# A change to a kernel

A Trainium2 kernel in raw Bass. Each change is traced through the code before it is run; then its result is given, and at the end why.

## The inputs

The reference program's inputs, by name, type and shape:

~~~text
L0_attn_x: float32 [4, 1024, 128]
L0_attn_Wz0: float32 [128, 128]
L0_attn_bz0: float32 [128]
L0_attn_Wh0: float32 [128, 128]
L0_attn_bh0: float32 [128]
L0_attn_Wz1: float32 [128, 128]
L0_attn_bz1: float32 [128]
L0_attn_Wh1: float32 [128, 128]
L0_attn_bh1: float32 [128]
L0_ffn_slot_init: float32 [64, 128]
L0_ffn_w1: float32 [256, 64]
L0_ffn_b1: float32 [64]
L0_ffn_w2: float32 [64, 64]
L0_ffn_b2: float32 [64]
L0_ffn_tau: float32 [1]
L0_ffn_Wih: float32 [384, 128]
L0_ffn_Whh: float32 [384, 128]
L0_ffn_bih: float32 [384]
L0_ffn_bhh: float32 [384]
L0_ffn_wq: float32 [128, 32]
L0_ffn_bq: float32 [32]
L0_ffn_wk: float32 [128, 32]
L0_ffn_bk: float32 [32]
L0_ffn_wv: float32 [128, 128]
L0_ffn_bv: float32 [128]
L0_ffn_ln_g: float32 [128]
L0_ffn_ln_b: float32 [128]
L0_ffn_wvp: float32 [128, 128]
L0_ffn_bvp: float32 [128]
L0_ffn_wo: float32 [128, 128]
L0_ffn_bo: float32 [128]
L1_attn_Wq: float32 [128, 128]
L1_attn_bq: float32 [128]
L1_attn_Wk: float32 [128, 128]
L1_attn_bk: float32 [128]
L1_attn_Wv: float32 [128, 128]
L1_attn_bv: float32 [128]
L1_attn_Wo: float32 [128, 128]
L1_attn_bo: float32 [128]
L1_attn_sample_idx: int32 [35]
L1_ffn_gate_w: float32 [2, 128]
L1_ffn_w1: float32 [2, 128, 512]
L1_ffn_b1: float32 [2, 512]
L1_ffn_w2: float32 [2, 512, 128]
L1_ffn_b2: float32 [2, 128]
L1_ffn_sw1: float32 [128, 512]
L1_ffn_sb1: float32 [512]
L1_ffn_sw2: float32 [512, 128]
L1_ffn_sb2: float32 [128]
L2_attn_Wq: float32 [128, 1024]
L2_attn_bq: float32 [1024]
L2_attn_Wk: float32 [128, 1024]
L2_attn_bk: float32 [1024]
L2_attn_Wv: float32 [128, 1024]
L2_attn_bv: float32 [1024]
L2_attn_Wo: float32 [1024, 128]
L2_attn_bo: float32 [128]
L2_ffn_router_w: float32 [8, 128]
L2_ffn_w13: float32 [8, 128, 512]
L2_ffn_w2: float32 [8, 256, 128]
L3_attn_norm_w: float32 [128]
L3_attn_skip_w: float32 [256, 128]
L3_attn_in_w: float32 [256, 128]
L3_attn_conv_w: float32 [256, 1, 4]
L3_attn_conv_b: float32 [256]
L3_attn_wd1: float32 [64, 256]
L3_attn_wd2: float32 [256, 64]
L3_attn_wd2_b: float32 [256]
L3_attn_wb: float32 [16, 256]
L3_attn_wc: float32 [16, 256]
L3_attn_A_log: float32 [256, 16]
L3_attn_W_D: float32 [256]
L3_attn_out_w: float32 [128, 256]
L3_ffn_Wr: float32 [128, 8]
L3_ffn_br: float32 [8]
L3_ffn_W1: float32 [8, 128, 512]
L3_ffn_b1: float32 [8, 512]
L3_ffn_W2: float32 [8, 512, 128]
L3_ffn_b2: float32 [8, 128]
~~~

## The kernel

This version passes the check below. Parts that the changes do not touch are left out, as marked.

~~~python
import numpy as np
import concourse.bass as bass
from concourse import mybir
from contextlib import ExitStack
F32 = mybir.dt.float32
FR = mybir.dt.float32r
I32 = mybir.dt.int32
ALU = mybir.AluOpType
ACT = mybir.ActivationFunctionType
AX = mybir.AxisListType.X
FILL = -3.0e38
NB, L, D = 4, 1024, 128
T = NB * L
NT = T // 128
CH = 512
NCH = T // CH
GROUPS = [
# ... lines 18 to 38 left out
LAST = 8
def place():
    off, at, spans = 0, {}, []
# ... lines 42 to 65 left out
class Sig:
    def __init__(self, lent, keys):
        self.sem, first = lent
        self.keys, self.n = list(keys), 0
        self.place = {k: first + j + 1 for j, k in enumerate(self.keys)}
        assert len(self.place) == len(self.keys), "an event twice"
        lent[1] += len(self.keys)
    def __call__(self, key):
        assert self.keys[self.n] == key, (self.keys[self.n], key)
        self.n += 1
        return self.sem, 1
    def at(self, key):
        return self.sem, self.place[key]
# ... lines 79 to 81 left out
    def wait_ge(self, sem, n):
        if n > self.passed.get(id(sem), 0):
            self.eng.wait_ge(sem, n)
            self.passed[id(sem)] = n
class Arena:
    def __init__(self, mem, memr, size, at=0):
        self.mem, self.memr, self.size, self.o = mem, memr, size, at
    def __call__(self, cols, rows=128, dt=F32):
        assert self.o + cols <= self.size, ("arena", self.o + cols, self.size)
        v = (self.memr if dt == FR else self.mem)[0:rows, self.o:self.o + cols]
        self.o += cols
        return v.bitcast(dt) if dt == I32 else v
def g3(ap, n):
    return ap.rearrange("p (n k) -> p n k", n=n)
def spread(ap, k):
    return ap.unsqueeze(2).to_broadcast([ap.shape[0], ap.shape[1], k])
def ch(ap, i, k=CH):
    return ap[:, i * k:(i + 1) * k]
def tile(ap, i):
    return ap[:, i * 128:(i + 1) * 128]
# ... lines 102 to 108 left out
def build(nc, wp, xT_d, sidx_d, cs_d, vecs_d, out_d):
    at, spans, WN = place()
    ctx = ExitStack()
    lone = lambda n: ctx.enter_context(nc.semaphore(n))
    sem = Semaphores(lone)
    s_w = [lone(f"s_w{i}") for i in range(len(GROUPS))]
# ... lines 115 to 120 left out
    rows_d = nc.dram_tensor("rows", (NCH, 32, CH), F32).ap()
    base = (nc.sbuf_base + 63) // 64 * 64
    SMN = 512
    TN = (nc.sbuf_usable_end - base) // 4 - WN - 2 * T - SMN - 64
    mem = {}
    for name, n in (("W", WN), ("XT", T), ("XK", T), ("SM", SMN), ("TMP", TN)):
        mem[name] = nc.alloc_sbuf_tensor_at(name, [128, n], F32, offset=base)
# ... lines 128 to 130 left out
    W = mem["W"]
    XT, XK, SM = mem["XT"][:, :], mem["XK"][:, :], mem["SM"][:, :]
    PSALL = nc.alloc_psum_tensor("ps", [128, 4096], F32)[:, :]
    PS = [PSALL[:, i * 512:(i + 1) * 512] for i in range(8)]
    def w(name):
        r, o, c = at[name]
        return W[0:r, o:o + c]
    arena = lambda: Arena(mem["TMP"], mem["TMPr"], TN)
    arena_xk = lambda: Arena(mem["XK"], mem["XKr"], T)
# ... lines 140 to 146 left out
    turn = lambda out, x, ident: nc.tensor.transpose(out, x, ident)
# ... lines 148 to 151 left out
    acopy = lambda o, a: nc.scalar.copy(o, a)
    copy = lambda o, a: nc.vector.tensor_copy(o, a)
    tt = lambda o, a, b, op: nc.vector.tensor_tensor(o, a, b, op)
# ... lines 155 to 157 left out
    gtt = lambda o, a, b, op: nc.gpsimd.tensor_tensor(o, a, b, op)
    minus = lambda o, a, h: tt(o, a, h.bitcast(F32), ALU.subtract)
# ... lines 160 to 173 left out
        def pool(e):
            nc.gpsimd.drain().then_inc(s_fence, 1)
            e.wait_ge(s_fence, 4 * n)
        return dict(pe=pe, dve=dve, act=scalar, pool=pool, n=n)
    XP = 4096 + 256
    xh_all, xl_all = mem["TMPr"][:, XP:XP + T], mem["TMPr"][:, XP + T:XP + 2 * T]
    LN_SRC = lambda k: XK if k == 5 else XT
    LN_ROUTE = {5: ("rwT", 3)}
    LN_ALONE = [k for k in (1, 2, 3, 4, 5, 8) if k <= LAST]
    ln_plans = {}
    for k in LN_ALONE:
        p = ln_plans[k] = [("centre", (k, 0)), ("centre", (k, 1))]
        for i in range(NCH):
# ... lines 187 to 193 left out
            if k in LN_ROUTE and i > 1:
                p.append(("route", (k, i - 2)))
        if k < 8:
            p.append(("back", (k, 7)))
        if k in LN_ROUTE:
            p += [("route", (k, 6)), ("route", (k, 7))]
    ln_all = [x for k in LN_ALONE for x in ln_plans[k]]
    ln_cen = Sig(sem("ln_centred"), of(ln_all, "centre"))
    ln_sq = Sig(sem("ln_squares"), of(ln_all, "norm"))
    ln_sd = Sig(sem("ln_deviation"), of(ln_all, "norm"))
    ln_rs = Sig(sem("ln_reciprocal"), of(ln_all, "norm"))
    ln_xk = Sig(sem("ln_normed"), of(ln_all, "norm"))
# ... lines 206 to 210 left out
    ln_lg = Sig(sem("ln_logits"), of(ln_all, "route"))
    def layernorm(k):
        ar = arena()
        junk = [ar(512) for _ in range(2)]
        ss, rs, sd = SM[:, 0:32], SM[:, 32:64], SM[:, 480:512]
        src, plan = LN_SRC(k), ln_plans[k]
        last, routed = k == 8 or k == LAST, k in LN_ROUTE
        if last:
            plan = [(s, a) for s, a in plan if s in ("centre", "norm")]
        pc, pt = PS[0:4], PS[4:7]
        q4 = lambda ap, i: ap[:, 4 * i:4 * i + 4]
        def pe(e):
            for step, (_, i) in plan:
# ... lines 224 to 229 left out
                elif step == "back":
# ... lines 231 to 233 left out
                    for j in range(4):
                        r = turn(tile(pt[i % 3], j), tile(XK, 4 * i + j), w("ident"))
                    r.then_inc(*ln_tr((k, i)))
                elif step == "route":
                    name, g = LN_ROUTE[k]
                    e.wait_ge(*ln_xa.at((k, i)))
                    e.wait_ge(s_w[g], 16)
                    for c in range(4 * i, 4 * i + 4):
                        r = mm(PS[7][:, c * 8:c * 8 + 8], tile(XT, c), w(name))
# ... lines 243 to 248 stand in the diff
                    for j in range(4):
                        c = 4 * i + j
# ... lines 251 to 254 left out
                elif step == "back" and routed:
                    e.wait_ge(*ln_tr.at((k, i)))
                    acopy(ch(XT, i), pt[i % 3]).then_inc(*ln_xa((k, i)))
        def dve(e):
            for step, (_, i) in plan:
                if step == "norm":
# ... lines 261 to 263 left out
                    tt(g3(ch(XK, i), 4), g3(pc[i % 4], 4), spread(q4(rs, i), 128), ALU.mult).then_inc(*ln_xk((k, i)))
                elif step == "back" and routed:
                    x, h, l = ch(XT, i), ch(xh_all, i), ch(xl_all, i)
                    e.wait_ge(*ln_xa.at((k, i)))
                    copy(h, x).then_inc(*ln_xh((k, i)))
                    e.wait_ge(*ln_xh.at((k, i)))
                    minus(l, x, h).then_inc(*ln_xl((k, i)))
                elif step == "back":
                    e.wait_ge(*ln_tr.at((k, i)))
                    copy(ch(XT, i), pt[i % 3]).then_inc(*ln_xv((k, i)))
        def sync(e):
            if last:
                for i in range(NCH):
# ... lines 277 to 283 stand in the diff
        Ba, Bz, Bs, Bg, Bh = ([ar(512) for _ in range(3)] for _ in range(5))
        nb, bh5 = SM[:, 64:66], SM[:, 66:68]
# ... lines 286 to 298 left out
        before = lambda p, n: seq[p - n]
        def pe(e):
            e.wait_ge(s_w[0], 16)
            for p, (l, i) in enumerate(seq):
# ... lines 303 to 306 left out
                if p >= 4:
                    e.wait_ge(*sg.at(before(p, 4)))
                    e.wait_ge(*gg.at(before(p, 4)))
# ... lines 310 to 312 left out
        def scalar(e):
            e.wait_ge(s_w[0], 16)
            e.wait_ge(*bias.at("bh5"))
            for p, (l, i) in enumerate(seq):
                pz, ph = PS[2 * (p % 4)], PS[2 * (p % 4) + 1]
                e.wait_ge(*zh.at((l, i)))
                if p >= 3:
                    e.wait_ge(*hs.at(before(p, 3)))
# ... lines 321 to 323 left out
        def dve(e):
            nc.vector.memset(eps, 1e-5).then_inc(s_eps, 1)
            nc.vector.memset(power, -0.5).then_inc(s_eps, 1)
            e.wait_ge(s_w[0], 16)
# ... lines 328 to 330 left out
            for p, (l, i) in enumerate(seq):
                a, z, s, g = Ba[p % 3], Bz[p % 3], Bs[p % 3], Bg[p % 3]
                e.wait_ge(*sg.at((l, i)))
                if p >= 3:
                    e.wait_ge(*hs.at(before(p, 3)))
# ... lines 336 to 341 left out
                if l == 0:
                    h = ch(H1, i)
                    first = H1[:, i * 512 - 1:i * 512] if i % 2 else 0.5
                else:
                    h = Bh[i % 3]
                    first = Bh[(i - 1) % 3][:, 511:512] if i % 2 else 0.5
# ... lines 348 to 350 left out
        def pool(e):
            for i in range(NCH):
                e.wait_ge(*hs.at((1, i)))
                gtt(ch(XT, i), ch(XT, i), Bh[i % 3], ALU.add).then_inc(*added(i))
        return dict(pe=pe, dve=dve, act=scalar, pool=pool)
    def stage2():
        ar = arena()
# ... lines 358 to 375 left out
        ident = w("ident")
# ... lines 377 to 388 left out
        top, sub, ex, rep, neq, kept = (Sig(sem("s2_" + n), range(NCH)) for n in ("top8", "shifted", "exp", "replaced", "taken", "kept"))
# ... lines 390 to 515 left out
        def dve(e):
# ... lines 517 to 583 left out
            s3, p3 = g3(sc, 4), g3(PS[2][0:64, 0:256], 4)
# ... lines 585 to 612 left out
        def pool(e):
            for i in range(NCH):
                e.wait_ge(*ex.at(i))
                e.wait_ge(*neq.at(i))
                gtt(c4(E, i), c4(E, i), c4(R, i), ALU.mult).then_inc(*kept(i))
        return dict(pe=pe, dve=dve, act=scalar, pool=pool)
    def stage3():
        ar = arena()
        NU = 560
        hm, hmT, ident, ones = w("hm"), w("hmT"), w("ident"), w("ones")
# ... lines 623 to 634 left out
        ar.o = mark
# ... lines 636 to 702 left out
        plan_b1, plan_b2, plan = [], [], []
        kv0 = keys_values(0)
        for _ in range(4):
# ... lines 706 to 764 left out
        def bank_free(e, s, a):
            before = bank3[s, a][1]
# ... lines 767 to 851 left out
        def unit_pe(e, step, u):
            b, j = divmod(u, 5)
            if step == "score":
# ... lines 855 to 858 left out
                kh, kl = KTs[b % 2]
# ... lines 860 to 960 left out
        def side_dve(e, step, a):
# ... lines 962 to 974 left out
            elif step == "hot":
# ... lines 976 to 978 left out
                k, before = hot_of[step, a]
# ... lines 980 to 996 left out
            elif step == "uhot":
                b, i, j = a
                k, before = hot_of[step, a]
# ... lines 1000 to 1107 left out
        def pool(e):
            nc.gpsimd.dma_start(sidx, sidx_d.partition_broadcast(128)).then_inc(s_idx, 16)
            for step, a in plan_b1 + plan_b2:
                side_pool(e, step, a)
            fence_a["pool"](e)
            for step, a in plan:
                side_pool(e, step, a)
        fence_a = fence()
        return dict(pe=pe, dve=dve, act=scalar, pool=pool)
    def stage4():
        ar, ax = arena(), arena_xk()
# ... lines 1119 to 1131 left out
        plan, second, pend = [("x", 0), ("choose", 0)], [], []
# ... lines 1133 to 1158 left out
        high, low = Sig(sem("s4_high"), order), Sig(sem("s4_low"), order)
# ... lines 1160 to 1252 left out
        def pool(e):
            for step, a in plan:
                if step == "choose":
                    xl, (h0x, l0x, h1x, l1x) = xb[a % 2][1], mb[a % 2]
                    e.wait_ge(*ch_mask.at(a))
                    e.wait_ge(*x_low.at(a))
                    if a >= 2:
                        e.wait_ge(*up_pe.at((a - 2, 7)))
                    gtt(l1x, xl.bitcast(F32), mask, ALU.mult).then_inc(*l1(a))
                    e.wait_ge(*l1.at(a))
                    gtt(l0x, xl.bitcast(F32), l1x.bitcast(F32), ALU.subtract).then_inc(*l0(a))
        return dict(pe=pe, dve=dve, act=scalar, pool=pool)
    def stage5():
        ar = arena()
# ... lines 1267 to 1275 left out
        co, ident = w("coss"), w("ident")
# ... lines 1277 to 1307 left out
        plan = [("weights", 0), ("x", (0, 0)), ("x", (0, 1))]
# ... lines 1309 to 1346 left out
        st = of(plan, "state")
# ... lines 1348 to 1356 left out
        def bank_free(e, s, a):
            before = bank2[s, a][1]
# ... lines 1359 to 1452 left out
        def scalar(e):
            e.wait_ge(s_w[3], 16)
            for step, a in plan:
# ... lines 1456 to 1461 left out
                elif step == "query" and a[1] < 2:
# ... lines 1463 to 1467 left out
                    for r in (0, 64):
                        last = act(q[r:r + 64, :], p[r0:r0 + 64, :], ACT.Relu, bias=bb[r0:r0 + 64, :])
# ... lines 1470 to 1477 left out
                elif step == "state":
                    k, before = sbuf_of[a]
# ... lines 1480 to 1489 left out
        def dve(e):
# ... lines 1491 to 1494 left out
            for step, a in plan:
# ... lines 1496 to 1512 left out
                elif step == "query" and a[1] > 1:
# ... lines 1514 to 1518 left out
                    for r in (0, 64):
                        last = ts(q[r:r + 64, :], p[r0:r0 + 64, :], bb[r0:r0 + 64, :], 0.0, ALU.add, ALU.max)
                    last.then_inc(*q_dve(a))
                elif step == "value":
# ... lines 1523 to 1527 left out
                    tt(v5(sets[m % 2][4])[:, c, :, 0:64], g3(bank(step, a)[:, 256:512], 4), g3(bvr[:, o:o + 256], 4), ALU.add).then_inc(*v_dve(a))
# ... lines 1529 to 1533 left out
                elif step == "out":
# ... lines 1535 to 1543 left out
                    tt(g3(ch(Ok, c, 256), 4), o4[:, :, 0:64], spread(dn, 64), ALU.mult).then_inc(*o_out(a))
                elif step == "oturn":
                    m, h = a
                    e.wait_ge(*t_act.at(a))
                    minus(ch(OT[1], h), PS[7], ch(OT[0], h)).then_inc(*t_dve(a))
# ... lines 1549 to 1557 left out
                elif step == "wo":
# ... lines 1559 to 1561 left out
                    copy(Wo[0], x).then_inc(*wo_dve((a, "high")))
                    e.wait_ge(*wo_dve.at((a, "high")))
                    minus(Wo[1], x, Wo[0]).then_inc(*wo_dve((a, "low")))
        def pool(e):
            e.wait_ge(s_cs, 16)
            for step, a in plan:
                if step == "query":
                    m, h = a
                    i = its[m][2]
                    Qr, Qe = sets[m % 2][0:2]
                    e.wait_ge(*(q_act if h < 2 else q_dve).at(a))
                    set_free(e, m)
                    gtt(ch(Qe, h), ch(Qr, h), ch(CS, i), ALU.mult).then_inc(*q_pool(a))
        def sync(e):
            e.wait_ge(s_fence, 4 * begun)
            nc.sync.dma_start(CS, cs_d).then_inc(s_cs, 16)
            nc.sync.dma_start(bvr, vecs_d[1:2, :].partition_broadcast(128)).then_inc(s_bv, 16)
        begun = fences[0]
# ... lines 1580 to 1592 stand in the diff
        def down(a):
            _, e, i, c = a
            if c == (nd - 1 if e == 0 else 0):
                plan.append(("gate", (k, e, i)))
            plan.append(("down", a))
        for e in range(8):
            for i in range(NCH):
                for c in range(nd):
                    a = (k, e, i, c)
                    plan.append(("up", a))
                    second.append(a)
                    if len(second) > 1:
# ... lines 1605 to 1614 stand in the diff
                            plan.append(("split", (k, i + 2)))
                    if len(pend) > ahead - 1:
                        down(pend.pop(0))
                    if e == 1 and i == 0 and c == 0:
                        plan.append(("row", (k, NCH - 1)))
                if i == 1 and e + 1 < 8:
                    plan.append(("weights", (k, e + 1)))
        pend.append(second.pop(0))
        plan.append(("parts", pend[-1]))
        for a in pend:
            down(a)
        return plan
    moe_plans = {k: moe_plan(k) for k in MOE if k <= LAST}
    moe_all = [x for k in moe_plans for x in moe_plans[k]]
    moe_on = [k for k in MOE if k <= LAST]
# ... lines 1630 to 1642 stand in the diff
    mo_up = Sig(sem("moe_up"), mo_ups)
    mo_up2 = Sig(sem("moe_up_second"), [a for a in mo_ups if a[0] == 6])
    mo_silu = Sig(sem("moe_silu"), [a for a in mo_ups if a[0] == 6])
# ... lines 1646 to 1651 left out
    mo_nb = Sig(sem("moe_bias_negated"), ("nb",))
    mo_down = Sig(sem("moe_down"), of(moe_all, "down"))
    gates = of(moe_all, "gate")
# ... lines 1655 to 1671 stand in the diff
            pairs = [(PS[1], PS[2]), (PS[3], PS[4]), (PS[5], PS[6])]
            po, rb, rt = [PS[7]], None, ax
        else:
# ... lines 1675 to 1682 stand in the diff
            kh, kl = wb[x % 2]
            e.wait_ge(s_w[g], 16)
            if x >= 2:
                e.wait_ge(*mo_down.at((k, x - 2, NCH - 1, nd - 1)))
            u, d = up_w[:, x * nu * 128:(x + 1) * nu * 128], dn_w[:, x * nd * 128:(x + 1) * nd * 128]
            copy(kh[:, 0:nu * 128], u)
            copy(kh[:, nu * 128:], d).then_inc(*me_w((k, x, "high")))
            e.wait_ge(*me_w.at((k, x, "high")))
            minus(kl[:, 0:nu * 128], u, kh[:, 0:nu * 128])
            minus(kl[:, nu * 128:], d, kh[:, nu * 128:]).then_inc(*me_w((k, x, "low")))
        def front(e):
            at_ = lambda name: mr_dve.at((k, name))
            sig = lambda name: mr_dve((k, name))
            nc.vector.memset(pr, FILL)
            if k == 6:
                nc.vector.memset(rp, FILL).then_inc(*sig("fill"))
                e.wait_ge(*ln_lg.at((5, 7)))
                copy(LG, PS[7][:, 0:256]).then_inc(*sig("logits"))
            else:
                nc.vector.memset(g3(msk, 8)[:, :, 1:8], 1.0)
                nc.vector.memset(g3(msk, 8)[:, :, 0:1], 0.0).then_inc(*sig("fill"))
                tt(l3, l3, w("brr").unsqueeze(1).to_broadcast([128, NT, 8]), ALU.add).then_inc(*sig("logits"))
            e.wait_ge(*at_("logits"))
# ... lines 1706 to 1711 stand in the diff
            nc.vector.reciprocal(s, s).then_inc(*sig("reciprocal"))
            e.wait_ge(*at_("reciprocal"))
            e.wait_ge(*at_("fill"))
            tt(p3, l3, spread(s, 8), ALU.mult).then_inc(*sig("probs"))
# ... lines 1716 to 1722 stand in the diff
                    e.wait_ge(*mr_dve.at((k, b - 1, BATCH[k][2].split()[-1])))
                for c in range(8):
                    last = nc.vector.max(V8[:, c * 8:c * 8 + 8], pb[:, c, :])
                last.then_inc(*sig("top"))
                e.wait_ge(*at_("top"))
                if k == 6:
                    stt(sb2, v3[:, :, 0], 1e-6, v3[:, :, 1], ALU.add, ALU.add).then_inc(*sig("pair"))
                    e.wait_ge(*at_("pair"))
                    nc.vector.reciprocal(sb2, sb2).then_inc(*sig("pair_reciprocal"))
                    copy(g3(rp, 8)[:, :, 0:2], v3[:, :, 0:2]).then_inc(*sig("first"))
                else:
                    nc.vector.tensor_tensor_scan(cum, msk, V8, 0.0, ALU.mult, ALU.add).then_inc(*sig("cum"))
                    e.wait_ge(*at_("cum"))
                    ts(cum, cum, 0.8, None, ALU.is_lt).then_inc(*sig("below"))
                    e.wait_ge(*at_("below"))
                    nc.vector.memset(c3[:, :, 0:1], 1.0).then_inc(*sig("always"))
                    e.wait_ge(*at_("always"))
                    tt(rp, V8, cum, ALU.mult).then_inc(*sig("kept_probs"))
            elif r == 1:
                if k == 6:
                    e.wait_ge(*at_("first"))
                else:
                    e.wait_ge(*at_("kept_probs"))
                    ts(cum, cum, -FILL, FILL, ALU.mult, ALU.add).then_inc(*sig("fill"))
                    e.wait_ge(*at_("fill"))
                    tt(rp, rp, cum, ALU.add).then_inc(*sig("kept_or_fill"))
                    e.wait_ge(*at_("kept_or_fill"))
                for c in range(8):
                    last = nc.vector.match_replace(R[:, c * 16:c * 16 + 16], rp[:, c * 8:c * 8 + 8],
                                                   pr[:, (8 * b + c) * 16:(8 * b + c) * 16 + 16], FILL)
                last.then_inc(*sig("replaced"))
            else:
                e.wait_ge(*at_("replaced"))
                tt(wk, r3, pb, ALU.not_equal).then_inc(*sig("taken"))
                e.wait_ge(*at_("taken"))
                tt(wk, wk, pb, ALU.mult).then_inc(*sig("kept"))
# ... lines 1759 to 1764 stand in the diff
        plan = moe_plans[k]
        order, gorder = of(plan, "up"), of(plan, "gate")
# ... lines 1767 to 1771 left out
        bank0 = turns([(s, a) for s, a in plan if s in ("gate", "row")], 1)
        low = lambda a: (mo_lpool if k == 6 and odd(a) else mo_ldve).at(a)
        nB1 = SM[:, 340:372]
        unit = lambda a: slice(4 * a[1] + a[3], 4 * a[1] + a[3] + 1)
# ... lines 1776 to 1782 stand in the diff
                    i = a[1]
# ... lines 1784 to 1803 stand in the diff
                            e.wait_ge(*mo_prod.at(back(a, 3)))
                        pg, pu = pairs[nth[a] % 3]
                        mm3(pg, (tile(wh, c), tile(wl, c)), xs).then_inc(*mo_up(a))
                        mm3(pu, (tile(wh, 2 + c), tile(wl, 2 + c)), xs).then_inc(*mo_up2(a))
                    else:
                        if nth[a] >= 5:
                            e.wait_ge(*low(back(a, 5)))
                        mm3(ups[nth[a] % 5], (tile(wh, c), tile(wl, c)), xs).then_inc(*mo_up(a))
                elif step == "down":
                    _, x, i, c = a
                    wh, wl = wb[x % 2]
                    q = gth[k, x, i]
                    e.wait_ge(*low(a))
                    if k == 6:
                        e.wait_ge(*mr_dve.at((k, "logits")))
                    if c == 0 and q >= len(po):
                        e.wait_ge(*mg_out.at(gback((k, x, i), len(po))))
                    mm3(po[q % len(po)], (tile(wh, nu + c), tile(wl, nu + c)), hb[nth[a] % NH], c == 0, c == nd - 1).then_inc(*mo_down(a))
        def scalar(e):
            for step, a in plan:
                if step == "split":
                    acopy(ch(xh_all, a[1]), ch(XT, a[1])).then_inc(*m8_xh(a[1]))
                elif step == "front":
                    e.wait_ge(*mr_dve.at((k, "shifted")))
# ... lines 1828 to 1835 stand in the diff
                        e.wait_ge(*mg_out.at(gback(a, 2)))
                    acopy(gb[gth[a] % 2], PS[0]).then_inc(*mg_act(a))
# ... lines 1838 to 1847 left out
                elif step == "parts" and k == 6:
# ... lines 1849 to 1851 left out
                    acopy(hb[nth[a] % NH][0], fb[nth[a] % 3]).then_inc(*mo_high(a))
                elif step == "parts" and a[3] < 3:
                    e.wait_ge(*mo_high.at(a))
                    e.wait_ge(*mo_nb.at("nb"))
                    if nth[a] >= 4:
                        e.wait_ge(*low(back(a, 4)))
                    act(rb[nth[a] % 4], hb[nth[a] % NH][0].bitcast(F32), ACT.Identity, bias=nB1[:, unit(a)]).then_inc(*mo_qact(a))
# ... lines 1859 to 1865 stand in the diff
            for step, a in plan:
                if step == "front":
# ... lines 1868 to 1877 stand in the diff
                    if nth[a] >= 3:
                        e.wait_ge(*low(back(a, 3)))
                    tt(fb[nth[a] % 3], pairs[nth[a] % 3][1], sb[nth[a] % 2], ALU.mult).then_inc(*mo_prod(a))
                elif step == "parts" and k == 8:
                    if a[3] == 3:
                        e.wait_ge(*mo_high.at(a))
                        if nth[a] >= 4:
                            e.wait_ge(*low(back(a, 4)))
# ... lines 1886 to 1889 left out
                    stt(hb[nth[a] % NH][1], ups[nth[a] % 5], nB1[:, unit(a)], rb[nth[a] % 4], ALU.max, ALU.subtract).then_inc(*mo_ldve(a))
                elif step == "parts" and not odd(a):
                    h, l = hb[nth[a] % NH]
                    e.wait_ge(*mo_high.at(a))
                    minus(l, fb[nth[a] % 3], h).then_inc(*mo_ldve(a))
                elif step == "down" and a[3] == nd - 1:
# ... lines 1896 to 1899 left out
                    e.wait_ge(*mg_act.at(g))
# ... lines 1901 to 1904 left out
                    else:
                        stt(v, o, B2[:, x:x + 1], gt, ALU.add, ALU.mult).then_inc(*mg_out(g))
# ... lines 1907 to 1922 stand in the diff
                    gtt(l, fb[nth[a] % 3], h.bitcast(F32), ALU.subtract).then_inc(*mo_lpool(a))
                elif step == "down" and a[3] == nd - 1:
                    _, x, i, c = a
                    g, y = (k, x, i), ch(XT, i)
                    e.wait_ge(*mg_out.at(g))
                    if x:
                        e.wait_ge(*mg_add.at((k, x - 1, i)))
                    gtt(y, y, vb[gth[g] % 2], ALU.add).then_inc(*mg_add(g))
        return dict(pe=pe, dve=dve, act=scalar, pool=pool)
    def stage6():
        return moe_stage(6)
    Wtap = w("w13")[:, 0:1024]
    def scan_stage():
# ... lines 1936 to 1942 stand in the diff
        Bb, Ub, Hb, Cb = ([ar(512) for _ in range(n)] for n in (4, 6, 4, 4))
        Cr = [ar(512) for _ in range(2)]
        pC, pn, Ab, Yp, pr = PS[1], PS[2], (PS[0], PS[3], PS[4]), PS[5:7], PS[7]
        skT, cb = w("skT"), SM[:, 328:330]
        Bw = [ar(512, 32), ar(512, 32)]
        BCs = [ar(512, 64, FR), ar(512, 64, FR)]
        s2 = ar(32, 64, FR)
# ... lines 1950 to 1955 left out
        def prepare(i):
            yield [("open", (i, 0))]
            yield [("gate", (i, 0)), ("conv", (i, 0))]
            yield [("conv_out", (i, 0))]
            yield [("shut", (i, 0)), ("open", (i, 1))]
            yield [("gate", (i, 1)), ("conv", (i, 1))]
            yield [("conv_out", (i, 1))]
            yield [("shut", (i, 1)), ("rank", i)]
# ... lines 1964 to 1969 left out
        NORM = {6: ("centre", "square", "root", "norm", "back", "rows", "back2", "rows2"),
                7: ("centre", "square", "root", "norm", "back", "rows", "logits")}
        norm = lambda n, i: [(s, (n, i)) for s in NORM[n]]
# ... lines 1973 to 1979 stand in the diff
                  1: [("gate", (0, 1))]}
        nxt = None
        for g in range(-2, GN + 1):
# ... lines 1983 to 1999 left out
            if nxt is not None and g % 16 != 0:
                plan += next(nxt, [])
            i, j = divmod(g, 16)
            if 1 <= i < NCH and 2 <= j < 9:
                plan.append(norm(7, i - 1)[j - 2])
            if g >= 0 and i + 2 < NCH and j >= 9:
                plan += norm(6, i + 2)[j - 9:j - 8] if j < 15 else norm(6, i + 2)[6:8]
        plan.append(("result", NCH - 1))
        plan += norm(7, NCH - 1)
# ... lines 2009 to 2013 left out
        xs_dve = Sig(sem("s7_x"), of(plan, "shut"))
# ... lines 2015 to 2024 left out
        read = lambda g, x: (hc_pool if by_pool(g) else hc_dve).at((g, x))
        c_act = Sig(sem("s7_carried"), [(g, e) for g, e in GE if g // 16 % 2 == 0])
        n_cen, n_sq, n_x = (Sig(sem("s7_norm_" + n), of(plan, p)) for n, p in (("centred", "centre"), ("squares", "square"), ("normed", "norm")))
        n_va, n_rt, n_tr = (Sig(sem("s7_norm_" + n), of(plan, p)) for n, p in (("variance", "root"), ("root", "root"), ("turned", "back")))
        n_xa, n_tr2, n_xk = (Sig(sem("s7_norm_" + n), of(plan, p)) for n, p in (("rows", "rows"), ("turned2", "back2"), ("rows2", "rows2")))
# ... lines 2030 to 2041 left out
        before, holder = {}, {}
# ... lines 2043 to 2047 left out
        def bank_free(e, s, a):
            last = before[s, a]
# ... lines 2050 to 2054 left out
        def pe(e):
            e.wait_ge(s_w[5], 16)
            for step, a in plan:
                if step == "centre":
                    n, i = a
                    last = norm_let_go[a]
# ... lines 2061 to 2072 left out
                        r = turn(tile(pn, j), tile(x, j), w("ident"))
# ... lines 2074 to 2086 left out
                        r = turn(tile(pn, j), tile(x, j), w("ident"))
# ... lines 2088 to 2122 left out
                elif step == "read" and not by_pool(a):
# ... lines 2124 to 2129 left out
                    mm(pC, s2[:, 16 + n:17 + n].to_broadcast([64, 128]), BC).then_inc(*c_pe(a))
                elif step == "tail":
                    i, n = divmod(a, 16)
                    for x in range(2):
# ... lines 2134 to 2138 left out
                        mm(Yp[x], w("ident"), Cb[(2 * a + x) % 4], n == 0, n == 15).then_inc(*y_pe((a, x)))
# ... lines 2140 to 2145 left out
        def carry(e, g, x):
            if g >= 0 and g // 16 % 2 == 0:
                j = x * 16 + g % 16
                e.wait_ge(*h_dve.at((g, x)))
                acopy(car[:, j:j + 1], Hb[(2 * g + x) % 4][:, 511:512]).then_inc(*c_act((g, x)))
        def scalar(e):
            e.wait_ge(s_w[5], 16)
            act(negA, w("Alog"), ACT.Exp).then_inc(*s_aexp("A"))
            e.wait_ge(*const.at("A"))
            for step, a in plan:
# ... lines 2156 to 2163 left out
                elif step == "norm":
# ... lines 2165 to 2172 left out
                elif step == "rows":
                    e.wait_ge(*n_tr.at(a))
                    acopy(ch(XT, a[1]), pn).then_inc(*n_xa(a))
                elif step == "logits":
# ... lines 2177 to 2182 stand in the diff
                elif step == "open":
                    i, x = a
# ... lines 2185 to 2188 left out
                elif step == "conv_out":
# ... lines 2190 to 2192 left out
                    act(ch(sets[i % 2][1], x), bank("conv", a), ACT.Tanh, scale=0.5, bias=cb[:, x:x + 1]).then_inc(*xt_act(a))
                    if i:
                        e.wait_ge(*dl_dve.at(i - 1))
                    act(ch(ev, x), bank("conv", a), ACT.Identity, scale=0.5, bias=cb[:, x:x + 1]).then_inc(*ev_act(a))
# ... lines 2197 to 2206 left out
                elif step == "bc_out":
# ... lines 2208 to 2210 left out
                    acopy(Bw[a % 2], bank("bc", a)[0:32, :]).then_inc(*raw_act(a))
# ... lines 2212 to 2223 left out
        def dve(e):
            ts(cb, w("convb"), 0.5, None, ALU.mult).then_inc(*const("bias"))
            copy(s2, w("ss2")).then_inc(*const("select"))
# ... lines 2227 to 2229 left out
            tt(g3(Wtap, 4), g3(Wtap, 4), w("inT").unsqueeze(1).to_broadcast([128, 4, 256]), ALU.mult).then_inc(*taps("taps"))
            for step, a in plan:
                if step == "gate":
# ... lines 2233 to 2266 left out
                elif step == "body":
                    i, n = divmod(a, 16)
                    for x in range(2):
                        q, j = 2 * a + x, x * 16 + n
                        first = 0.0 if i % 2 == 0 else car[:, j:j + 1]
# ... lines 2272 to 2279 left out
                        nc.vector.tensor_tensor_scan(Hb[q % 4], Ab[q % 3], Ub[q % 6], first, ALU.mult, ALU.add).then_inc(*h_dve((a, x)))
# ... lines 2281 to 2302 left out
        def pool(e):
            e.wait_ge(s_eps, 2)
            for step, a in plan:
                if step == "root":
                    n, i = a
                    r = root(i) if n == 6 else root(i)[:, 0:4]
                    e.wait_ge(*n_sq.at(a))
                    if n == 6:
                        nc.gpsimd.tensor_scalar(r[:, 4:8], q4(ss, i), 1 + 1e-5, 1e-10, ALU.mult, ALU.add)
# ... lines 2312 to 2317 stand in the diff
                    gtt(dx, dl, xs, ALU.mult).then_inc(*dx_pool(a))
                elif step == "head":
                    i, n = divmod(a, 16)
                    dx = sets[i % 2][3]
                    e.wait_ge(s_row_in[a % 4], 16 * (a // 4 + 1))
                    e.wait_ge(*dx_pool.at(i))
                    for x in range(2):
                        q = 2 * a + x
                        if q >= 6:
                            e.wait_ge(*h_dve.at(GE[q - 6]))
                        gtt(Ub[q % 6], ch(dx, x), Bb[a % 4], ALU.mult).then_inc(*u_pool((a, x)))
                elif step == "body" and by_pool(a):
                    k = pool_turn[a]
                    e.wait_ge(s_row_c[k % 2], 16 * (k // 2 + 1))
                    for x in range(2):
                        q = 2 * a + x
                        e.wait_ge(*h_dve.at((a, x)))
                        if a >= 2:
                            e.wait_ge(*y_pe.at((a - 2, x)))
                        gtt(Cb[q % 4], Cr[k % 2], Hb[q % 4], ALU.mult).then_inc(*hc_pool((a, x)))
        def sync(e):
            e.wait_ge(*me_w.at((6, 7, "low")))
# ... lines 2340 to 2355 left out
        return dict(pe=pe, dve=dve, act=scalar, pool=pool, sync=sync)
# ... lines 2357 to 2364 left out
    weights = lambda g: nc.sync.dma_start(W[:, spans[g][0]:spans[g][1]], wp[:, src[g]:src[g] + spans[g][1] - spans[g][0]])
# ... lines 2366 to 2377 left out
        for part in (s if isinstance(s, list) else [s]):
# ... lines 2379 to 2388 left out
        for part in parts:
# ... lines 2390 to 2394 left out
        for part in parts:
# ... lines 2396 to 2400 left out
        for part in parts:
# ... lines 2402 to 2406 left out
        for part in parts:
# ... lines 2408 to 2417 left out
        for part in parts:
# ... lines 2419 to 2521 left out
~~~

## The check

Each version is built for the chip and then run in the instruction-level simulator with its race detector on. The run must end, and the outputs must be finite and agree with the reference within bounds. A version can fail by a data race, a semaphore race, a deadlock, NaN or inf, wrong values, a read of memory that it has not written, or a refusal by the build. The simulator fills memory that was never written with NaN and refuses most reads of bytes that still belong to an earlier tile.

## Change 1, to the kernel above

~~~diff
--- before.py
+++ after.py
@@ -243,6 +243,8 @@
                     r.then_inc(*ln_lg((k, i)))
         def scalar(e):
             e.wait_ge(s_eps, 1)
+            if k == 5:
+                first_weights_high(e, 6)
             for step, (_, i) in plan:
                 if step == "norm":
                     e.wait_ge(*ln_cen.at((k, i)))
@@ -277,7 +279,10 @@
                     e.wait_ge(*ln_xk.at((k, i)))
                     nc.sync.dma_start(out_d.rearrange("b (n p) d -> p (b n) d", p=128)[:, 4 * i:4 * i + 4, :],
                                       g3(ch(XK, i), 4)).then_inc(s_out, 16)
-        return dict(pe=pe, dve=dve, act=scalar, sync=sync)
+        def pool(e):
+            if k == 5:
+                first_weights_low(e, 6)
+        return dict(pe=pe, dve=dve, act=scalar, pool=pool, sync=sync)
     def stage1():
         ar = arena()
         H1 = ar(T)
@@ -1580,13 +1585,15 @@
         return dict(pe=pe, dve=dve, act=scalar, pool=pool, sync=sync)
     MOE = {6: dict(nu=4, nd=2, ahead=3, g=4), 8: dict(nu=4, nd=4, ahead=4, g=6)}
     FRONT = "logits max shifted sum reciprocal probs".split()
-    BATCH = {6: ("top pair pair_reciprocal first", "replaced", "taken kept scaled"),
-             8: ("top cum below always kept_probs", "fill kept_or_fill replaced", "taken kept")}
+    BATCH = {6: ("top pair pair_reciprocal first", "replaced", "taken kept scaled high low"),
+             8: ("top cum below always kept_probs", "fill kept_or_fill replaced", "taken kept high low")}
     LG = mem["TMP"][:, TN - 256:TN]
+    first_w = {6: (768, w("w13")[:, 0:512], w("w2e")[:, 0:256]), 8: (1024, w("W1")[:, 0:512], w("W2")[:, 0:512])}
+    first_wb = {k: [mem["TMPr"][:, TN - 256 - j * n:TN - 256 - (j - 1) * n] for j in (2, 1)] for k, (n, u, d) in first_w.items()}
     def moe_plan(k):
         nd, ahead = MOE[k]["nd"], MOE[k]["ahead"]
         plan, second, pend = [], [], []
-        part = {6: (0, 1, 1), 8: (0, 1, 2)}[k]
+        part, start = {6: (0, 1, 1), 8: (0, 1, 2)}[k], {6: (2, 2, 2), 8: (2, 3, 4)}[k]
         if k == 8:
             plan += [("split", (k, 0)), ("split", (k, 1))]
         plan.append(("front", k))
@@ -1605,10 +1612,13 @@
                         pend.append(second.pop(0))
                         plan.append(("parts", pend[-1]))
                     if e == 0:
-                        b = 0 if i == 0 else (i + 1) // 2 if i % 2 else None
-                        if b is not None and b < 4:
-                            plan += [("route", (k, b, r)) for r in range(3) if part[r] == c]
-                        j = i * nd + c - (nd + 1)
+                        u = i * nd + c
+                        if u == 1:
+                            plan.append(("probs", k))
+                        plan += [("route", (k, 0, r)) for r in range(3) if start[r] == u]
+                        if i and i % 2 == 0:
+                            plan += [("route", (k, i // 2, r)) for r in range(3) if part[r] == c]
+                        j = u - (nd + 1)
                         if j >= 0 and j % nd == 0:
                             plan.append(("row", (k, j // nd)))
                         if k == 8 and c == 1 and i + 2 < NCH:
@@ -1630,13 +1640,16 @@
     mr_keys = []
     for st, a in moe_all:
         if st == "front":
-            mr_keys += [(a, "fill")] + [(a, n) for n in FRONT]
+            mr_keys += [(a, n) for n in ["fill"] + FRONT[:3]]
+        elif st == "probs":
+            mr_keys += [(a, n) for n in FRONT[3:]]
         elif st == "route":
             mr_keys += [(a[0], a[1], n) for n in BATCH[a[0]][a[2]].split()]
     mr_dve = Sig(sem("moe_route"), mr_keys)
     mr_act = Sig(sem("moe_route_exp"), moe_on)
     mr_zero = Sig(sem("moe_rows_zeroed"), moe_on)
-    me_w = Sig(sem("moe_weights"), [(k, e, s) for k in moe_on for e in range(8) for s in ("high", "low")])
+    me_w = Sig(sem("moe_weights"), [(k, e, s) for k in moe_on for e in range(1, 8) for s in ("high", "low")])
+    mf_high, mf_low = (Sig(sem("moe_first_weights_" + n), moe_on) for n in ("high", "low"))
     me_sel = Sig(sem("moe_select"), moe_on)
     odd = lambda a: a[3] % 2 == 1
     mo_ups = of(moe_all, "up")
@@ -1655,17 +1668,29 @@
     mg_pe, mg_act = (Sig(sem("moe_gate_" + n), gates) for n in ("pe", "act"))
     mg_out, mg_add = (Sig(sem("moe_" + n), gates) for n in ("gated", "added"))
     rows = of(moe_all, "row")
-    mw_pe, mw_act, mw_dve = (Sig(sem("moe_row_" + n), rows) for n in ("pe", "high", "low"))
+    mw_pe, mw_act = (Sig(sem("moe_row_" + n), rows) for n in ("pe", "act"))
     m8_xh, m8_xl = Sig(sem("moe_x_high"), range(NCH)), Sig(sem("moe_x_low"), range(NCH))
     sem.keep()
+    def first_weights_high(e, k):
+        n, u, d = first_w[k]
+        kh = first_wb[k][0]
+        e.wait_ge(s_w[MOE[k]["g"]], 16)
+        acopy(kh[:, 0:512], u)
+        acopy(kh[:, 512:], d).then_inc(*mf_high(k))
+    def first_weights_low(e, k):
+        n, u, d = first_w[k]
+        kh, kl = first_wb[k]
+        e.wait_ge(*mf_high.at(k))
+        gtt(kl[:, 0:512], u, kh[:, 0:512].bitcast(F32), ALU.subtract)
+        gtt(kl[:, 512:], d, kh[:, 512:].bitcast(F32), ALU.subtract).then_inc(*mf_low(k))
     def moe_stage(k):
         nu, nd, ahead, g = (MOE[k][n] for n in ("nu", "nd", "ahead", "g"))
         nw = nu + nd
-        ar, ax = Arena(mem["TMP"], mem["TMPr"], TN - 256), arena_xk()
-        WT, WK = ar(T, 40, FR), ar(256)
-        assert ar.o == XP
+        ar, ax = Arena(mem["TMP"], mem["TMPr"], TN - 256 - 2 * first_w[k][0]), arena_xk()
+        WT, WK = ar(T, 40, FR), ar(64)
+        ar.o = XP
         ar.o += 2 * T
-        wb = [(ar(nw * 128, dt=FR), ar(nw * 128, dt=FR)) for _ in range(2)]
+        wb = [first_wb[k], (ar(nw * 128, dt=FR), ar(nw * 128, dt=FR))]
         s8 = ar(8, 40, FR)
         if k == 6:
             sb, fb = [ar(512) for _ in range(2)], [ar(512) for _ in range(3)]
@@ -1675,8 +1700,11 @@
             rb, rt = [ax(512) for _ in range(4)], ar
             ups, po = PS[1:6], PS[6:8]
         pr, V8, R, rp, cum, msk = rt(NT * 16), rt(64), rt(128), rt(64), rt(64), rt(64)
+        wko = rt.o
+        WKR = [rt(320, dt=FR) for _ in range(2)]
+        WKF = [rt.mem[:, wko + 320 * j:wko + 320 * j + 320] for j in range(2)]
         m, s, s2 = SM[:, 96:128], SM[:, 128:160], SM[:, 160:192]
-        l3, p3, w3 = g3(LG, NT), g3(pr, NT)[:, :, 0:8], g3(WK, NT)
+        l3, p3, wk = g3(LG, NT), g3(pr, NT)[:, :, 0:8], g3(WK, 8)
         v3, r3, c3 = g3(V8, 8), g3(R, 8)[:, :, 0:8], g3(cum, 8)
         up_w, dn_w = (w(n) for n in (("w13", "w2e") if k == 6 else ("W1", "W2")))
         def weights(e, x):
@@ -1706,6 +1734,9 @@
             nc.vector.tensor_reduce(m, l3, AX, ALU.max).then_inc(*sig("max"))
             e.wait_ge(*at_("max"))
             tt(l3, l3, spread(m, 8), ALU.subtract).then_inc(*sig("shifted"))
+        def probs(e):
+            at_ = lambda name: mr_dve.at((k, name))
+            sig = lambda name: mr_dve((k, name))
             e.wait_ge(*mr_act.at(k))
             nc.vector.tensor_reduce(s, l3, AX, ALU.add).then_inc(*sig("sum"))
             e.wait_ge(*at_("sum"))
@@ -1716,7 +1747,7 @@
         def route(e, b, r):
             at_ = lambda name: mr_dve.at((k, b, name))
             sig = lambda name: mr_dve((k, b, name))
-            wk, pb, sb2 = w3[:, 8 * b:8 * b + 8, :], p3[:, 8 * b:8 * b + 8, :], s2[:, 8 * b:8 * b + 8]
+            pb, sb2 = p3[:, 8 * b:8 * b + 8, :], s2[:, 8 * b:8 * b + 8]
             if r == 0:
                 e.wait_ge(*mr_dve.at((k, "probs")))
                 if b:
@@ -1759,6 +1790,14 @@
                 if k == 6:
                     e.wait_ge(*at_("kept"))
                     tt(wk, wk, spread(sb2, 8), ALU.mult).then_inc(*sig("scaled"))
+                high, low = g3(WKR[b % 2], 8)[:, :, 0:8], g3(WKR[b % 2], 8)[:, :, 32:40]
+                e.wait_ge(*at_("scaled" if k == 6 else "kept"))
+                e.wait_ge(*mr_zero.at(k))
+                if b >= 2:
+                    e.wait_ge(*mw_pe.at((k, 2 * b - 3)))
+                copy(high, wk).then_inc(*sig("high"))
+                e.wait_ge(*at_("high"))
+                tt(low, wk, g3(WKF[b % 2], 8)[:, :, 0:8], ALU.subtract).then_inc(*sig("low"))
         hb = [(ar(512, dt=FR), ar(512, dt=FR)) for _ in range(ahead + 2)]
         gb = [ax(512) for _ in range(2)]
         vb = [ax(512) for _ in range(2)]
@@ -1776,7 +1815,7 @@
         def bank0_free(e, s, a):
             before = bank0[s, a][1]
             if before is not None:
-                e.wait_ge(*(mg_act if before[0] == "gate" else mw_dve).at(before[1]))
+                e.wait_ge(*(mg_act if before[0] == "gate" else mw_act).at(before[1]))
         def pe(e):
             for step, a in plan:
                 if step == "row":
@@ -1784,20 +1823,20 @@
                     bank0_free(e, step, a)
                     e.wait_ge(*mr_dve.at((k, i // 2, BATCH[k][2].split()[-1])))
                     for j in range(4):
-                        c = 4 * i + j
-                        r = turn(tile(PS[0][0:8, :], j), WK[:, c * 8:c * 8 + 8], w("ident"))
+                        c = 4 * (i % 2) + j
+                        r = turn(tile(PS[0][0:40, :], j), WKF[i // 2 % 2][:, c * 40:c * 40 + 40], w("ident"))
                     r.then_inc(*mw_pe(a))
                 elif step == "gate":
                     _, x, i = a
                     bank0_free(e, step, a)
-                    e.wait_ge(*mw_dve.at((k, i)))
+                    e.wait_ge(*mw_act.at((k, i)))
                     e.wait_ge(*me_sel.at(k))
                     mm(PS[0], s8[:, x:x + 1].to_broadcast([40, 128]), ch(WT, i)[0:40, :]).then_inc(*mg_pe(a))
                 elif step == "up":
                     _, x, i, c = a
                     wh, wl = wb[x % 2]
                     xs = (ch(xh_all, i), ch(xl_all, i))
-                    e.wait_ge(*me_w.at((k, x, "low")))
+                    e.wait_ge(*(me_w.at((k, x, "low")) if x else mf_low.at(k)))
                     e.wait_ge(*(ln_xl.at((5, i)) if k == 6 else m8_xl.at(i)))
                     if k == 6:
                         if nth[a] >= 3:
@@ -1828,8 +1867,7 @@
                     act(LG, LG, ACT.Exp).then_inc(*mr_act(k))
                 elif step == "row":
                     e.wait_ge(*mw_pe.at(a))
-                    e.wait_ge(*mr_zero.at(k))
-                    acopy(ch(WT, a[1])[0:8, :], PS[0][0:8, :]).then_inc(*mw_act(a))
+                    acopy(ch(WT, a[1])[0:40, :], PS[0][0:40, :]).then_inc(*mw_act(a))
                 elif step == "gate":
                     e.wait_ge(*mg_pe.at(a))
                     if gth[a] >= 2:
@@ -1859,7 +1897,6 @@
         def dve(e):
             e.wait_ge(s_w[7], 16)
             copy(s8, w("sel16r")).then_inc(*me_sel(k))
-            weights(e, 0)
             if k == 8:
                 ts(nB1, B1, -1.0, None, ALU.mult).then_inc(*mo_nb("nb"))
                 e.wait_ge(*mo_nb.at("nb"))
@@ -1868,10 +1905,8 @@
                     front(e)
                 elif step == "route":
                     route(e, a[1], a[2])
-                elif step == "row":
-                    x = ch(WT, a[1])
-                    e.wait_ge(*mw_act.at(a))
-                    minus(x[32:40, :], PS[0][0:8, :], x[0:8, :]).then_inc(*mw_dve(a))
+                elif step == "probs":
+                    probs(e)
                 elif step == "up" and k == 6:
                     e.wait_ge(*mo_silu.at(a))
                     e.wait_ge(*mo_up2.at(a))
@@ -1907,16 +1942,14 @@
                 elif step == "weights":
                     weights(e, a[1])
         def pool(e):
-            if k == 6:
-                e.wait_ge(*me_w.at((k, 0, "low")))
-                nc.gpsimd.memset(WT.bitcast(F32), 0.0).then_inc(*mr_zero(k))
+            for x in WKF:
+                last = nc.gpsimd.memset(x, 0.0)
+            last.then_inc(*mr_zero(k))
             for step, a in plan:
                 if step == "split":
                     i = a[1]
                     e.wait_ge(*m8_xh.at(i))
                     gtt(ch(xl_all, i), ch(XT, i), ch(xh_all, i).bitcast(F32), ALU.subtract).then_inc(*m8_xl(i))
-                    if i == 1:
-                        nc.gpsimd.memset(WT.bitcast(F32), 0.0).then_inc(*mr_zero(k))
                 elif step == "parts" and k == 6 and odd(a):
                     h, l = hb[nth[a] % NH]
                     e.wait_ge(*mo_high.at(a))
@@ -1936,7 +1969,7 @@
         negA, car, ss = SM[:, 244:276], SM[:, 276:308], SM[:, 0:32]
         root = lambda i: SM[:, 372 + 8 * i:380 + 8 * i]
         q4 = lambda ap, i: ap[:, 4 * i:4 * i + 4]
-        ar = Arena(mem["TMP"], mem["TMPr"], TN - 256)
+        ar = Arena(mem["TMP"], mem["TMPr"], TN - 256 - 2 * first_w[8][0])
         sets = [tuple(ar(1024) for _ in range(4)) for _ in range(2)]
         ev = ar(1024)
         d1 = ar(512, 64)
@@ -1973,7 +2006,7 @@
         turning = {i: ((i + 1) % NCH, (i + 2) % NCH) for i in range(NCH)}
         turning[6], turning[7] = (7, 2), (5, 3)
         both = lambda s: [(s, (0, 0)), (s, (0, 1))]
-        plan = norm(6, 0) + both("conv") + both("conv_out") + both("shut") + norm(6, 1)[:3]
+        plan = norm(6, 0) + [("weights", 8)] + both("conv") + both("conv_out") + both("shut") + norm(6, 1)[:3]
         plan += [("rank", 0), ("bc", 0), ("rank_out", 0), ("bc_out", 0)] + both("delta")
         plan += [("softplus", (0, 0)), ("bc_low", 0), ("softplus", (0, 1)), ("explog", 0), ("dx", 0)]
         beside = {-1: [("open", (0, 0))] + norm(6, 1)[3:4], 0: [("gate", (0, 0)), ("open", (0, 1))] + norm(6, 1)[4:],
@@ -2177,6 +2210,8 @@
                     i = a[1]
                     e.wait_ge(*n_lg.at(a))
                     acopy(LG[:, 32 * i:32 * i + 32], pn[:, 0:32]).then_inc(*n_lgs(a))
+                elif step == "weights":
+                    first_weights_high(e, 8)
                 elif step == "rows2":
                     e.wait_ge(*n_tr2.at(a))
                     act(ch(XK, a[1]), pn, ACT.Copy, scale=w("normw")).then_inc(*n_xk(a))
@@ -2312,6 +2347,8 @@
                     nc.gpsimd.tensor_scalar(r[:, 0:4], q4(ss, i), 1e-5, None, ALU.add).then_inc(*n_va(a))
                     e.wait_ge(*n_va.at(a))
                     gtt(r, r, power if n == 6 else power[:, 0:4], ALU.pow).then_inc(*n_rt(a))
+                elif step == "weights":
+                    first_weights_low(e, 8)
                 elif step == "dx":
                     sk, xs, dl, dx = sets[a % 2]
                     e.wait_ge(*dl_dve.at(a))
~~~

### Trace

**Step 1. The hunks in order.**
- `layernorm`: for k=5, Act calls `first_weights_high(e, 6)` before its plan, and a new `pool` calls `first_weights_low(e, 6)`.
- `BATCH`: adds "high low". `first_w` and `first_wb` place weight buffers in TMP just below LG.
- `moe_plan`: adds a "probs" step, `start`, and new places for "route".
- Semaphores: `mr_keys` is split at "probs"; `me_w` loses expert 0; `mf_high` and `mf_low` are new; `mw_act` replaces `mw_dve`.
- `moe_stage`: the arena end is lowered, WK shrinks to 64 columns, and `WKR`/`WKF` (2 × 320 columns) come from `rt`.
- `front`/`probs`/`route`: DVE now makes the high and low halves in `WKR`.
- PE, Act and DVE "row": one 40-row transpose into PS[0], then one 40-row copy to WT.
- `pool`: clears `WKF` at once; the waits before the old WT memsets are gone.
- Scan: arena lowered, and a "weights" step added on Act and Pool.

**Step 2. First weight buffers.** For k=6, n=768, so `first_wb` covers TN-1792..TN-1024 and TN-1024..TN-256. LG begins at TN-256, so the edges meet without overlap. Halves of 512 and 256 match `nu*128` and `nd*128`. For k=8, n=1024 splits 512 + 512. The `moe_stage` and scan arenas give up 1536 and 2048 columns, so no tile of those arenas lies there. Act writes kh with `mf_high`, Pool waits on it and writes kl with `mf_low`, and "up" for x=0 waits `mf_low.at(k)`. Expert 2 reuses this pair behind `mo_down.at((k, x - 2, NCH - 1, nd - 1))`. Where groups 4 and 6 are loaded is left out.

**Step 3. Does the new plan keep key order?** For k=6, nd=2: "probs" comes at u=1, batch 0's three rounds at u=2, row 0 at u=3 (j=0). Batch 1 runs at u=4 and 5, and row 2 comes at u=7. Batch 2 runs at u=8 and 9 and waits `mw_pe` of row 1, issued at u=5. Batch 3, at u=12 and 13, waits for row 3, issued at u=9. For k=8, nd=4: batch 0 runs at u=2, 3, 4 and row 0 at u=5; batch 1 runs at u=8, 9, 10 and row 2 comes at u=13. `mr_keys` walks the same plan, so keys and calls agree. No cycle appears here.

**Step 4. Row values.** `g3(WKR[b % 2], 8)` has eight groups of 40: columns 0:8 hold high, 32:40 hold low, 8:32 stay zero from the memset. PE waits for the batch's "low". Row i takes groups 4(i%2)..+3, and for row 7 that is groups 4..7 of `WKF[1]`. Each transpose is [128, 40] to [40, 128], four fill PS[0][0:40] across 512 columns, so Act reads only written bytes. Act's copy to FR leaves the already rounded high half and rounds the low half. `mw_act` now marks the only reader of PS[0] in a row, so `bank0_free` still covers the bank.

**Step 5. Who else touches the `WKF` bytes when Pool clears them, for k=6?** The line `po, rb, rt = [PS[7]], None, ax` puts `rt` in the XK arena. The tiles before `WKR` are 512+64+128+64+64+64 = 896 columns, so with nothing taken from `ax` earlier `WKF` is XK 896..1536: the end of chunk 1 and all of chunk 2. `gb` and `vb` are allocated later. Any earlier allocation would only move the range within XK.

The layernorm with k=5 has `LN_SRC = lambda k: XK if k == 5 else XT`. Its DVE writes `ch(XK, i)` in "norm", and PE reads `tile(XK, 4 * i + j)` in "back". These are the bytes being cleared.

**Step 6. Is the memset ordered after that layernorm?** Pool's new program in sequence is: wait `mf_high.at(6)`, two subtractions, then stage 6's `for x in WKF: last = nc.gpsimd.memset(x, 0.0)`. `mf_high(6)` is raised by Act before its first norm step, after only `s_eps` and `s_w[4]`. It says nothing of XK.

The removed line was `e.wait_ge(*me_w.at((k, 0, "low")))`. DVE raised that after its whole layernorm part, whose final "back" waits `ln_xa` of chunk 7, which Act raises after `ln_tr` of chunk 7. Hence all PE reads of XK were complete. The removed wait was a real order between the layernorm and Pool.

**Step 7. Could a fence between the two stages order it?** The lines that join stages are left out. The printed lines suggest joined parts: stage 6 waits `ln_xl.at((5, i))` per chunk in "up" and `ln_lg.at((5, 7))` in `front`, both needless after a fence of all engines. The driver also takes lists of parts (`s if isinstance(s, list) else [s]`). By contrast, `front` for k=8 shows no wait for Act's write of LG, which fits a fence before stage 8. DVE's own `memset(pr, FILL)` in XK is safe without a fence, since DVE reaches it after its "back" steps. Pool has no such history.

So, unless a fence in the left-out lines joins the stages, during the k=5 layernorm Pool can zero part of XK while PE reads it for "centre" or "back" and DVE writes it. The Trainium skill says engines run in parallel and synchronise only through semaphores, and apart from such a fence the printed lines show nothing that orders these accesses.

**Step 8. Remaining places.** For k=8, `rt` is `ar` in TMP. Its early memset also lost a wait, but the k=8 stage appears fenced from the scan. WT needs no memset, since Act writes all 40 rows before each gate. In the scan, "weights" on Act raises `mf_high(8)` and Pool follows; `s_w[6]`'s load is not shown. New operands are SBUF for Pool and Act, and Act alone reads PSUM there, which is legal.

**Step 9. Weighing.** The buffer layout, plan order and row path hold. The fault expected first is Pool's clearing of `WKF` in XK, unordered with DVE's norm writes and PE's reads in the k=5 layernorm. The race detector should report it ahead of any comparison of values. The reservation is the unprinted joining of stages: an all-engine fence there would remove it.

Verdict before the run: it fails with a data race (chance of passing: 14 in 100).

### Result

The version read memory that it had not written, or went out of bounds.

~~~text
RuntimeError: Attempt to read data for sbuf tensor XK_52 (id: 9) accessed memory that's potentially conflicting with
  - XKr_53 (line 129, 
~~~

## Trying a fix

The message, cut after "line 129,", refuses a read through `XK_52` because its bytes conflict with the overlaid tensor `XKr_53`. Step 4 missed this. For k=6 `rt` is `ax`: `WKR` comes from `memr`, but `WKF` slices `rt.mem`, that is XK. In `route`, `copy(high, wk)` writes through XKr, then `tt(low, wk, g3(WKF[b % 2], 8)...)` reads those bytes through XK; PE's row transposes do likewise. The added `WKF` line set this off. A repair can give the float32 view on the writing tensor, as the kernel's `h.bitcast(F32)` does. The same line serves k=8. Separately, step 6's unordered memset of XK is likely real if no fence joins the stages, so as a precaution Pool also gets a wait for the k=5 layernorm.

~~~diff
--- before.py
+++ after.py
@@ -1701,7 +1701,6 @@
             ups, po = PS[1:6], PS[6:8]
         pr, V8, R, rp, cum, msk = rt(NT * 16), rt(64), rt(128), rt(64), rt(64), rt(64)
-        wko = rt.o
         WKR = [rt(320, dt=FR) for _ in range(2)]
-        WKF = [rt.mem[:, wko + 320 * j:wko + 320 * j + 320] for j in range(2)]
+        WKF = [x.bitcast(F32) for x in WKR]
         m, s, s2 = SM[:, 96:128], SM[:, 128:160], SM[:, 160:192]
         l3, p3, wk = g3(LG, NT), g3(pr, NT)[:, :, 0:8], g3(WK, 8)
@@ -1943,4 +1942,6 @@
                     weights(e, a[1])
         def pool(e):
+            if k == 6:
+                e.wait_ge(*ln_lg.at((5, 7)))
             for x in WKF:
                 last = nc.gpsimd.memset(x, 0.0)
~~~

Memset, copy, subtraction and transposes now all name XKr for k=6 and TMPr for k=8, so no read crosses to the overlaid tensor. `ln_lg.at((5, 7))` follows PE's last read of XK in the layernorm, and nothing in that layernorm waits for Pool's memset, so no cycle arises. The addresses and space totals stay the same. The remaining risk is a hidden overlap or order, mainly around the early weight buffers, whose surrounding stages are left out. Chance of passing: 77 in 100.

The patched version passed the check.

The run confirms that with one tensor name for both views the check's refusal is gone. The new `WKF` line only quiets the check: the same operations touch the same addresses as before (not run on a chip). The wait on `ln_lg.at((5, 7))` rests on a guess at the left-out stage joins. The failing run reported no race, so its need is unproven. If no fence joins the stages, it adds order and gives up any overlap of Pool's clear with the k=5 layernorm.

## Why change 1 failed

The rule comes from the check and the message: most reads of bytes that still belong to another tensor are refused, whatever the ordering. Before the change the row path had no such pair of views: the PE transposed float32 `WK`, and the clear of `WT` went through `WT.bitcast(F32)`. With `mr_zero`, `at_("high")`, the "low" event and, from batch 2 on, the wait for `mw_pe`, the printed code shows no unordered access between the two views. The bitcast makes the reads name the tensor that wrote the bytes and leaves addresses as they were.

On a chip. Only the checker objects to this; by the code and the pages no harm to the result on a chip follows (not run).

The trace in hindsight. Step 4's counts hold, but it checked which bytes were written and assumed that two views of the same columns count as one tensor. It also left the rounding of the low half to Act's copy, although `tt(low, ...)` already writes that half into the float32r tile `WKR`, as `copy(high, wk)` does with the high half. `Arena.__call__` shows otherwise: `v = (self.memr if dt == FR else self.mem)`.

Step 5 computed the range correctly as 896..1536 but asked only who else used it, without comparing names.

Steps 6, 7 and 9 expected an early Pool clear to race the k=5 layernorm, and to be reported first. The failing run reported the refused read and no race, so that forecast is not borne out. The patched version adds a wait there, so its pass does not decide whether the clear was already ordered, and the joining lines are left out. The count in step 3 holds. Step 9's statement that the row path holds is false, since the row path is where the refused read lies. Step 8 noted that `rt` is in TMP for k=8 without seeing that `WKF` and `WKR` have two names there too, `TMP` and `TMPr`.

To carry over. When a change adds a second view of a buffer that exists under two tensor names, trace each write and read by tensor name as well as by column: in this simulator most reads under one name of bytes last written under the other are refused even when semaphores order them.
